# A change to a kernel

A Trainium2 kernel in raw Bass. Each change is traced through the code before it is run; then its result is given, and at the end why.

## The inputs

From the reference program:

~~~python
kernel_name = 'mk_cond_seq_d2_seqx_r2_14f5c3'
~~~

The reference program's inputs, by name, type and shape:

~~~text
x: float32 [2, 2048, 512]
cond_1024: float32 [2, 512]
L0_cond_attention_weights: float32 [512, 16]
L0_cond_temperature: float32 [1, 1, 16]
L0_cond_values: float32 [512, 16, 64]
L0_cond_operator: float32 [1024, 512]
L0_cond_ff1: float32 [1024, 512]
L0_cond_ff1_bias: float32 [1, 1, 512]
L0_cond_ff2: float32 [512, 512]
L0_cond_ff2_bias: float32 [1, 1, 512]
L0_cond_ln_gamma: float32 [512]
L0_cond_ln_beta: float32 [512]
L1_cond_W_ada: float32 [512, 3072]
L1_cond_b_ada: float32 [3072]
L1_cond_Wq: float32 [512, 512]
L1_cond_bq: float32 [512]
L1_cond_Wk: float32 [512, 512]
L1_cond_bk: float32 [512]
L1_cond_Wv: float32 [512, 512]
L1_cond_bv: float32 [512]
L1_cond_Wo: float32 [512, 512]
L1_cond_bo: float32 [512]
L1_cond_W1: float32 [512, 2048]
L1_cond_b1: float32 [2048]
L1_cond_W2: float32 [2048, 512]
L1_cond_b2: float32 [512]
~~~

## The kernel

This version passes the check below. Parts that the changes do not touch are left out, as marked.

~~~python
import numpy as np
from contextlib import ExitStack
import concourse.bass as bass
from concourse import mybir
F32 = mybir.dt.float32
F16 = mybir.dt.float16
ACT = mybir.ActivationFunctionType
ALU = mybir.AluOpType
AX = mybir.AxisListType
RMAX = bass.bass_isa.ReduceOp.max
P = 128
B, S, D = 2, 2048, 512
T = B * S
# ... lines 14 to 18 left out
NCH = T // CH
CPB = S // CH
KD = D // P
KH = HK // P
TPC = CH // P
# ... lines 24 to 29 stand in the diff
        self.nc, self.stack = nc, stack
        self.sems = []
        stack.callback(self.clear_sems)
    def sb(self, name, shape, dt=F32):
        return self.stack.enter_context(self.nc.sbuf_tensor(name, shape, dt))
    def ps(self, name, shape=(P, CH), dt=F32):
        return self.stack.enter_context(self.nc.psum_tensor(name, list(shape), dt))
    def sem(self, name):
        self.sems.append(self.nc.alloc_semaphore(name))
        return self.sems[-1]
    def clear_sems(self):
        if self.sems:
            self.nc.clear_and_free_semaphores(self.sems)
            self.nc.all_engine_barrier()
# ... lines 44 to 46 left out
def combine_moments(nc, dve, stats, mv, diff, stats_done, stats_before, mv_done, mv_before):
# ... lines 48 to 50 left out
    nc.vector.tensor_tensor(mv[:], halves[:, :, 1:3, 0], halves[:, :, 1:3, 1], ALU.add).then_inc(mv_done, 1)
    dve.wait_ge(mv_done, mv_before + 2)
    nc.vector.tensor_tensor(diff[:], diff[:], diff[:], ALU.mult).then_inc(mv_done, 1)
    dve.wait_ge(mv_done, mv_before + 3)
    nc.vector.scalar_tensor_tensor(mv[:, :, 1], diff[:], D / 4, mv[:, :, 1], ALU.mult, ALU.add).then_inc(mv_done, 1)
def bcast_rows(vec, n=P):
    return vec.partition_broadcast(n)
def phase_prepare(nc, a, s, w):
    with ExitStack() as stack:
# ... lines 60 to 83 left out
        gate = m.sb("p_gate", [P, B, TPB, H0])
# ... lines 85 to 91 left out
        ada = m.sb("p_ada", [B, 2, CH])
# ... lines 93 to 157 left out
        def _(sp):
            def load_x(n):
                sp.dma_start(x_tok[:, n % 2], x_v[n // KD, n % KD]).then_inc(x_in[n % 2], 16)
            def store_halves(n, names, tiles, sem):
# ... lines 162 to 175 left out
            sp.dma_start(temp[:], bcast_rows(a["L0_cond_temperature"].rearrange("a b h -> (a b h)"))).then_inc(aw_in, 16)
            load_x(1)
            sp.dma_start(inv_counts[:], bcast_rows(a["c_inv_counts"])).then_inc(consts_in, 16)
            sp.dma_start(counts[:], a["c_counts"]).then_inc(consts_in, 16)
            sp.dma_start(w["sel"][:], a["c_sel"]).then_inc(consts_in, 16)
            for n in range(NU):
# ... lines 182 to 187 left out
                if 2 <= n:
                    sp.wait_ge(ada_done, n - 1)
                    sp.dma_start(s["ada"][:, (n - 2) * CH:(n - 1) * CH], ada[:, n % 2]).then_inc(ada_stored, 16)
# ... lines 191 to 198 left out
            sp.wait_ge(g_stored, 16 * 2 * B)
# ... lines 200 to 203 left out
        def _(pool):
            def load_piece(n):
                pool.dma_start(staged(n), pieces[n][0]).then_inc(w_in[n % 2], 16)
            def load_ada(n):
                pool.dma_start(staged(n), ada_v[n]).then_inc(ada_in[n % 2], 16)
                pool.dma_start(b_ada[:, n % 2], bcast_rows(a["L1_cond_b_ada"][n * CH:(n + 1) * CH], B)).then_inc(ada_in[n % 2], 16)
# ... lines 210 to 217 left out
            pool.dma_start(ff1b[:], a["L0_cond_ff1"][D:2 * D, :].rearrange("(k p) n -> p k n", p=P)).then_inc(oper_in, 16)
# ... lines 219 to 241 left out
        def _(act):
            act.wait_ge(aw_in, 32)
            nc.scalar.activation(aw_hi[:], aw[:], ACT.Identity, scale=WS).then_inc(aw_split, 1)
            nc.scalar.mul(temp[:], temp[:], 1.0 / WS).then_inc(temp_scaled, 1)
# ... lines 246 to 266 left out
            def piece_hi(n):
                act.wait_ge(w_in[n % 2], 16 * (n // 2 + 1))
                nc.scalar.activation(pieces[n][1], staged(n), ACT.Identity, scale=WS).then_inc(w_hi_done, 1)
# ... lines 270 to 287 left out
            for j in range(KH):
                act.wait_ge(of_mm, j + 1)
                nc.scalar.activation(w["of_hi"][:, j], psW[j % 2][:], ACT.Identity, scale=WS).then_inc(of_hi_done, 1)
# ... lines 291 to 297 left out
        def _(dve):
            nc.vector.memset(ones[:], 1.0).then_inc(att_step, 1)
            dve.wait_ge(aw_split, 1)
            nc.vector.scalar_tensor_tensor(aw_lo[:], aw[:], WS, aw_hi[:], ALU.mult, ALU.subtract).then_inc(aw_split, 1)
            dve.wait_ge(att_step, 1)
            def mean(n):
# ... lines 304 to 308 left out
                nc.vector.tensor_tensor_scan(c32[:, r], ones[:, 0:1].to_broadcast([P, S]), xT[:, r], 0.0,
                                             ALU.mult, ALU.add).then_inc(scanned, 1)
# ... lines 311 to 313 left out
                for h in range(2):
                    half = slice(h * S // 2, (h + 1) * S // 2)
                    nc.vector.tensor_tensor(c32[:, r, half], c32[:, r, half], inv_counts[:, half],
                                            ALU.mult).then_inc(meaned, 1)
# ... lines 318 to 331 left out
            def gates(b):
# ... lines 333 to 340 left out
                nc.vector.tensor_tensor(att[:], att[:], temp[:].unsqueeze(1).to_broadcast([P, TPB, H0]),
                                        ALU.mult).then_inc(att_arg, 1)
                dve.wait_ge(att_exp, b + 1)
                nc.vector.tensor_tensor(atc[:], att[:], counts[:].unsqueeze(2).to_broadcast([P, TPB, H0]),
                                        ALU.mult).then_inc(att_step, 1)
# ... lines 346 to 350 left out
                nc.vector.tensor_tensor(gate[:, b], atc[:], att[:], ALU.mult).then_inc(gate_done, 1)
            def piece_lo(n):
                dve.wait_ge(w_hi_done, n + 1)
                nc.vector.scalar_tensor_tensor(pieces[n][2], staged(n), WS, pieces[n][1],
                                               ALU.mult, ALU.subtract).then_inc(w_lo_done, 1)
# ... lines 356 to 394 left out
        def _(pe):
            pe.wait_ge(ident_in, 16)
            def turn(n):
                pe.wait_ge(x_in[n % 2], 16 * (n // 2 + 1))
                for q in range(NQ):
                    if n > 0 or q >= 2:
                        pe.wait_ge(xT_written, 2 * (n * NQ + q - 1))
                    for k in range(QT):
                        last = nc.tensor.transpose(psT[q % 2][:, k * P:(k + 1) * P], x_tok[:, n % 2, q * QT + k, :], ident[:])
                    last.then_inc(x_turned, 1)
# ... lines 405 to 482 left out
def phase_layer0(nc, a, s, w):
    with ExitStack() as stack:
# ... lines 485 to 513 left out
        rows_in = m.sem("l_rows_in")
# ... lines 515 to 518 left out
        init = m.sem("l_init")
# ... lines 520 to 536 left out
        norm_done = m.sem("l_norm_done")
# ... lines 538 to 542 left out
        def _(sp):
# ... lines 544 to 552 left out
            sp.wait_ge(init, 1)
# ... lines 554 to 557 left out
            for t, name in ((b2, "L0_cond_ff2_bias"), (gamma, "L0_cond_ln_gamma"), (beta, "L0_cond_ln_beta")):
                src = a[name] if name != "L0_cond_ff2_bias" else a[name].rearrange("a b n -> (a b n)")
                sp.dma_start(t[:], bcast_rows(src)).then_inc(rows_in, 16)
# ... lines 561 to 575 left out
        def _(pool):
            pool.wait_ge(rows_in, 48)
            def add_bias(r, i):
                pool.wait_ge(x_in[r], 16 * i + 16)
                nc.gpsimd.tensor_tensor(y[:, r], y[:, r], b2[:].unsqueeze(1).to_broadcast([P, TPC, D]),
                                        ALU.add).then_inc(bias_added, 1)
            def add_beta(c, r):
                for t in range(TPC):
                    pool.wait_ge(gamma_done, TPC * c + t + 1)
                    nc.gpsimd.tensor_tensor(y[:, r, t], y[:, r, t], beta[:], ALU.add).then_inc(beta_done, 1)
# ... lines 586 to 594 left out
        def _(act):
            def gates(c, j):
# ... lines 597 to 599 left out
                nc.scalar.activation(gB[:, j % 2], psG[j % 2][:], ACT.Copy, scale=1.0 / WS).then_inc(gB_done, 1)
            def values(c):
                for j in range(2):
                    gates(c, j)
                for j in range(KH):
                    act.wait_ge(a32_done, KH * c + j + 1)
                    nc.scalar.copy(a_hi[:, j], a32[:, j % 2]).then_inc(a_hi_done, 1)
                    if j + 2 < KH:
                        gates(c, j + 2)
            def hidden(c):
                for o in range(KD):
# ... lines 611 to 613 left out
                    bias = w["b1"][:, o, bass.ds(c, 1)]
                    nc.scalar.activation(h32[:, o % 2], psF[o % 2][:], ACT.Relu, bias=bias, scale=1.0 / WS).then_inc(h32_done, 1)
                    nc.scalar.activation(h_hi[:, o], psF[o % 2][:], ACT.Relu, bias=bias, scale=1.0 / WS).then_inc(h_hi_done, 1)
            def norm(c, r):
                act.wait_ge(mv_done, TPC * c + TPC)
                nc.scalar.activation(std[:], mv[:, :, 1], ACT.Sqrt, bias=eps[:], scale=1.0 / D).then_inc(std_done, 1)
                act.wait_ge(nmr_done, c + 1)
                for t in range(TPC):
                    nc.scalar.activation(y[:, r, t], y[:, r, t], ACT.Identity, bias=nmr[:, t:t + 1],
                                         scale=rstd[:, t:t + 1]).then_inc(norm_done, 1)
            act.wait_ge(init, 2)
# ... lines 625 to 637 left out
        def _(dve):
            nc.vector.memset(g[:], 0.0).then_inc(init, 1)
            nc.vector.memset(eps[:], EPS_LN0).then_inc(init, 1)
            def values(c):
                for j in range(KH):
                    dve.wait_ge(gB_done, KH * c + j + 1)
                    if not (isinstance(c, int) and c == 0 and j < 2):
                        dve.wait_ge(a_hi_done, KH * c + j - 1)
                        dve.wait_ge(a_lo_done, KH * c + j - 1)
                    nc.vector.tensor_tensor(a32[:, j % 2], psV[j % 2][:], gB[:, j % 2], ALU.mult).then_inc(a32_done, 1)
                    if j >= 1:
                        low(c, j - 1)
                low(c, KH - 1)
# ... lines 651 to 659 left out
            def norm(c, r):
                dve.wait_ge(bias_added, c + 1)
                for t in range(TPC):
                    dve.wait_ge(f2_mm, TPC * c + t + 1)
                    nc.vector.scalar_tensor_tensor(y[:, r, t], psR[t % 2][:], 1.0 / WS, y[:, r, t],
                                                   ALU.mult, ALU.add).then_inc(res_done, 1)
# ... lines 666 to 672 left out
                nc.vector.scalar_tensor_tensor(nmr[:], mv[:, :, 0], -0.5, rstd[:], ALU.mult, ALU.mult).then_inc(nmr_done, 1)
                for t in range(TPC):
                    dve.wait_ge(norm_done, TPC * c + t + 1)
                    nc.vector.tensor_tensor(y[:, r, t], y[:, r, t], gamma[:], ALU.mult).then_inc(gamma_done, 1)
            dve.wait_ge(rows_in, 48)
# ... lines 678 to 690 left out
        def _(pe):
            def values(c, r, i):
                pe.wait_ge(mats_in[r], 80 * i + 80)
                for j in range(KH):
                    if not (isinstance(c, int) and c == 0 and j < 2):
                        pe.wait_ge(gB_done, KH * c + j - 1)
                        pe.wait_ge(a32_done, KH * c + j - 1)
                    cols = slice(j * P, (j + 1) * P)
                    pe.matmul(psG[j % 2][:], sel[:, j, :], g[:, r, :], start=True, stop=True)
                    split_product(pe, psV[j % 2][:], [(w["val_hi"][:, k, cols], w["val_lo"][:, k, cols], c_hi[:, r, k, :], c_lo[:, r, k, :])
                                                      for k in range(KD)]).then_inc(v_mm, 1)
# ... lines 702 to 732 left out
def phase_qkv(nc, a, s, w):
    with ExitStack() as stack:
# ... lines 735 to 764 left out
        norm_done = m.sem("q_norm_done")
# ... lines 766 to 789 left out
        def _(pool):
            for n in range(2):
                pool.dma_start(stage[:, n], pieces[n][0]).then_inc(stage_in[n], 16)
            for n, (_, hi, lo) in enumerate(pieces):
                pool.wait_ge(stage_in[n % 2], 16 * (n // 2 + 1))
                nc.gpsimd.tensor_scalar(stage[:, n % 2], stage[:, n % 2], WS, None, ALU.mult).then_inc(w64_done, 1)
# ... lines 796 to 838 left out
        def _(act):
            def norm(c, r):
# ... lines 841 to 843 left out
                nc.scalar.activation(std[:], mv[:, :, 1], ACT.Sqrt, bias=eps[:], scale=1.0 / D).then_inc(std_done, 1)
                act.wait_ge(nmr_done, c + 1)
# ... lines 846 to 853 stand in the diff
                    shift, scale = mod_c[:, 0, k, bass.ds(c, 1)], mod_c[:, 1, k, bass.ds(c, 1)]
                    nc.scalar.activation(hT32[:, k % 2], psT[k % 2][:], ACT.Identity, bias=shift, scale=scale).then_inc(h32_done, 1)
                    nc.scalar.activation(h_hi[:, r, k], psT[k % 2][:], ACT.Identity, bias=shift, scale=scale).then_inc(h_hi_done, 1)
            def queries_keys(c, r):
                for j in range(2 * KD):
# ... lines 859 to 861 left out
                    which, o = j // KD, j % KD
# ... lines 863 to 889 stand in the diff
            dve.wait_ge(mod_done, 1)
            for i, one in enumerate((0.0, 1.0)):
                nc.vector.tensor_scalar_add(mod_c[:, i].rearrange("p k (b c) -> p (k b) c", b=B),
                                            mod[:, i].rearrange("p k b -> p (k b)").unsqueeze(2).to_broadcast([P, KD * B, CPB]),
                                            one).then_inc(mod_done, 1)
            def norm(c, r, i):
# ... lines 896 to 902 left out
                if not (isinstance(c, int) and c == 0):
                    dve.wait_ge(norm_done, TPC * c)
                nc.vector.reciprocal(rstd[:], std[:]).then_inc(rstd_done, 1)
                dve.wait_ge(rstd_done, c + 1)
                nc.vector.scalar_tensor_tensor(nmr[:], mv[:, :, 0], -0.5, rstd[:], ALU.mult, ALU.mult).then_inc(nmr_done, 1)
            def modulate(c, r):
                for k in range(KD):
                    dve.wait_ge(h32_done, KD * c + k + 1)
                    dve.wait_ge(h_hi_done, KD * c + k + 1)
                    nc.vector.tensor_tensor(h_lo[:, r, k], hT32[:, k % 2], h_hi[:, r, k], ALU.subtract).then_inc(h_lo_done, 1)
# ... lines 913 to 920 left out
            modulate(0, 0)
            norm(1, 1, 0)
            queries_keys(0, 0)
            modulate(1, 1)
            with dve.Fori(0, NCH // 2 - 1) as i:
                for u in range(2):
# ... lines 927 to 929 left out
                    modulate(c + 1, 1 - r)
# ... lines 931 to 938 stand in the diff
                        pe.wait_ge(h_hi_done, KD * c + k - 1)
                    for t in range(TPC):
                        last = pe.transpose(psT[k % 2][:, t * P:(t + 1) * P], x[:, r, t, k * P:(k + 1) * P], ident[:])
                    last.then_inc(turned, 1)
            def queries_keys(c, r):
                pe.wait_ge(h_lo_done, KD * c + KD)
                for j in range(2 * KD):
                    name, cols = ("wq", "wk")[j // KD], slice(j % KD * P, (j % KD + 1) * P)
                    if not (isinstance(c, int) and c == 0 and j < 4):
                        if j < 4:
                            pe.wait_ge(v_done, TPC * c - TPC + j + 1)
                        else:
# ... lines 951 to 974 stand in the diff
        NH = P // DH
        NI = KD * NCH
        NG = KD * B
        MU = NH * TPC * CPB
# ... lines 979 to 981 left out
        for kt in range(TPB):
            here = min(MU - first_unit, 0 if kt == TPB - 1 else 5 if kt == 2 or kt > 0 and (kt - 1) not in ADDED else 4)
            UNITS.append(range(first_unit, first_unit + here))
            first_unit += here
        assert first_unit == MU
        R3 = 3 * DH
# ... lines 988 to 991 left out
        krows = w["krows"]
        ka = w["qkv"][0:R3, 0:NH]
        qa = m.sb("a_qa", [R3, NH, CH], F16)
        kb = m.sb("a_kb", [P, NH, S], F16)
# ... lines 996 to 999 left out
        parts = m.sb("a_parts", [P, MU])
# ... lines 1001 to 1015 left out
        qa_in = [m.sem(f"a_qa_in{i}") for i in range(2)]
# ... lines 1017 to 1024 stand in the diff
        m16_done = m.sem("a_m16_done")
# ... lines 1026 to 1048 left out
        def _(sp):
# ... lines 1050 to 1053 left out
            def next_qa(n, pair):
                sp.wait_ge(m_mm, MU * (n + 1) + (pair + 1) * MU // 2)
# ... lines 1056 to 1077 left out
            def item(n, g, cc, first=False, last_group=False):
# ... lines 1079 to 1083 left out
                if cc == CPB - 2 and not last_group:
                    for h in range(NH):
                        sp.wait_ge(m_mm, MU * (n + 1) + (h + 1) * MU // NH)
# ... lines 1087 to 1108 left out
            for h in range(NH):
                load_ka(0, h)
# ... lines 1111 to 1116 stand in the diff
                item(cc, 0, cc, first=cc == 0)
            with sp.Fori(1, NG - 1) as g:
# ... lines 1119 to 1125 left out
        def _(pool):
            def item(n):
                for j, kt in enumerate(ADDED[1:]):
# ... lines 1129 to 1132 left out
                        former = probs[:, ADDED[0] % 4]
                    else:
# ... lines 1135 to 1140 stand in the diff
        @block.scalar
        def _(act):
# ... lines 1143 to 1164 left out
            def result(n, slot):
# ... lines 1166 to 1169 left out
                bias = bv[:, group:group + 1] if isinstance(n, int) else bv[:, bass.ds(group, 1)]
                hi = o_hi[:, slot] if isinstance(n, int) else o_hi[:, bass.ds(slot, 1)].rearrange("p a t -> p (a t)")
                nc.scalar.activation(ob32[:], att[:], ACT.Identity, bias=bias).then_inc(ob_done, 1)
                nc.scalar.activation(hi, att[:], ACT.Identity, bias=bias).then_inc(o_hi_done, 1)
            def rows(n):
                act.wait_ge(r_mm, n + 1)
                slot = n % 2
                for h in range(NH):
                    out = qb[R3:P, slot, h] if isinstance(n, int) else qb[R3:P, bass.ds(slot, 1), h].rearrange("p a t -> p (a t)")
# ... lines 1179 to 1200 left out
            result(NI - 1, (NI - 1) % 2)
        @block.vector
# ... lines 1203 to 1211 stand in the diff
                    if u == 0 and not (isinstance(n, int) and n == 0):
                        dve.wait_ge(m16_done, n)
                    nc.vector.reduce_max(parts[:, u:u + 1], psM[u % RING][:], AX.X).then_inc(mx_part, 1)
                if MU - 1 in units:
                    dve.wait_ge(mx_part, MU * n + MU)
                    if not (isinstance(n, int) and n == 0):
                        dve.wait_ge(ml_done, n)
                        dve.wait_ge(r_mm, n)
                    nc.vector.tensor_reduce(m16[:], parts[:].rearrange("p (u k) -> p u k", k=CPB), AX.X, ALU.max).then_inc(m16_done, 1)
                    dve.wait_ge(m16_done, n + 1)
                    nc.vector.tensor_scalar(mcols[:, :, 0], m16[:], -1.0 / WS, None, ALU.mult).then_inc(mh_done, 1)
                    dve.wait_ge(mh_done, n + 1)
                    nc.vector.scalar_tensor_tensor(mcols[:, :, 1], mcols[:, :, 0], -WS, m16[:],
                                                   ALU.mult, ALU.subtract).then_inc(ml_done, 1)
            def reciprocal(n, part):
                cols = slice(part * CH // RZ, (part + 1) * CH // RZ)
                dve.wait_ge(z_out, n + 1)
                nc.vector.reciprocal(rz[:, cols], z32[:, cols]).then_inc(rz_done, 1)
            def normalise(n):
                dve.wait_ge(rz_done, RZ * n + RZ)
                dve.wait_ge(o_out, n + 1)
                nc.vector.tensor_tensor(att[:], o32[:], rz[:], ALU.mult).then_inc(att_done, 1)
# ... lines 1234 to 1259 left out
        def _(pe):
            def scores(n, kt, h):
# ... lines 1262 to 1273 left out
                pe.matmul(psS[unit % RING][:], kb[:, h, kt * P:(kt + 1) * P], q, start=True, stop=True).then_inc(s_mm, 1)
            def maxima(n, units):
                for u in units:
                    h, qt, k = u // (TPC * CPB), u // CPB % TPC, u % CPB
                    if u % (MU // 2) == 0:
                        pe.wait_ge(qa_in[u // (MU // 2)], 48 * n + 48)
                    if u == RING - 1 and not (isinstance(n, int) and n == 0):
                        pe.wait_ge(rows_done, NH * n)
                    if u % (TPC * CPB) == 0:
                        pe.wait_ge(ka_in[h], 48 * (n // CPB) + 48)
                    if u >= RING:
                        pe.wait_ge(mx_part, MU * n + u - RING + 1)
                    pe.matmul(psM[u % RING][:], qa[:, h, qt * P:(qt + 1) * P], ka[:, h, k * CH:(k + 1) * CH],
                              start=True, stop=True).then_inc(m_mm, 1)
# ... lines 1288 to 1294 left out
            def values(n, kt):
                pe.wait_ge(exp_done, NH * (TPB * n + kt + 1))
                if kt == 0 and not (isinstance(n, int) and n == 0):
                    pe.wait_ge(o_out, n)
                for h in range(NH):
                    rows_h = slice(h * DH, (h + 1) * DH)
                    last = pe.matmul(psO[rows_h, :], vb[:, kt, rows_h], probs[:, kt % 4, h], start=kt == 0, stop=kt == TPB - 1)
                return last
# ... lines 1303 to 1320 left out
            def item(n, first=False, last=False):
                for kt in range(TPB):
                    left = list(UNITS[kt])
                    def between(count):
                        if not last:
                            maxima(n + 1, left[:count])
# ... lines 1327 to 1341 left out
                        sum_added(n - 1)
                        between(1)
# ... lines 1344 to 1353 stand in the diff
            item(NI - 1, last=True)
            products(NI - 1, TPB - 1, lambda count: None)
            sum_added(NI - 1)
def phase_feed_forward(nc, a, s, w, out):
    with ExitStack() as stack:
        m = Memory(nc, stack)
        KF = FF // P
        ident = w["ident"]
        x = m.sb("f_x", [P, 2, TPC, D])
        xn = m.sb("f_xn", [P, TPC, D])
# ... lines 1364 to 1368 left out
        g32 = m.sb("f_g32", [P, 2, CH])
# ... lines 1370 to 1377 stand in the diff
        stats = m.sb("f_stats", [P, TPC, 6])
# ... lines 1379 to 1384 left out
        psT = [m.ps(f"f_psT{i}") for i in range(2)]
# ... lines 1386 to 1395 stand in the diff
        bo_added = m.sem("f_bo_added")
# ... lines 1397 to 1405 left out
        norm_done = m.sem("f_norm_done")
# ... lines 1407 to 1415 left out
        y_scaled = m.sem("f_y_scaled")
        y_done = m.sem("f_y_done")
        out_v = out.rearrange("b (c t p) d -> (b c) p t d", p=P, t=TPC)
        ADA = ("shift1", "scale1", "gate1", "shift2", "scale2", "gate2")
        def ada_part(b, name):
            i = ADA.index(name)
            return s["ada"][b, i * D:(i + 1) * D]
        block = stack.enter_context(nc.Block())
        @block.sync
        def _(sp):
            def load_o(c, r):
                for half, t in enumerate((o_hi, o_lo)):
# ... lines 1428 to 1430 left out
            def store(c, r):
# ... lines 1432 to 1441 stand in the diff
            with sp.Fori(0, NCH // 2 - 1) as i:
# ... lines 1443 to 1454 left out
        def _(pool):
            def batch(t, i, c):
                if isinstance(c, int):
                    return t[:, i, c // CPB:c // CPB + 1].to_broadcast([P, TPC, D])
                return t[:, i, bass.ds(c // CPB, 1)].to_broadcast([P, TPC, D])
            def add_bo(c, r, i):
                pool.wait_ge(x_in[r], 16 * i + 16)
                nc.gpsimd.tensor_tensor(x[:, r], x[:, r], batch(gated_bias, 0, c), ALU.add).then_inc(bo_added, 1)
# ... lines 1463 to 1471 stand in the diff
            add_b2(1, 1)
            with pool.Fori(0, NCH // 2 - 1) as i:
# ... lines 1474 to 1477 left out
        def _(act):
            def norm(c, r):
# ... lines 1480 to 1483 left out
                nc.scalar.activation(std[:], mv[:, :, 1], ACT.Sqrt, bias=eps[:], scale=1.0 / D).then_inc(std_done, 1)
                act.wait_ge(nmr_done, c + 1)
                for t in range(TPC):
                    nc.scalar.activation(xn[:, t], x[:, r, t], ACT.Identity, bias=nmr[:, t:t + 1],
                                         scale=rstd[:, t:t + 1]).then_inc(norm_done, 1)
            def modulate(c):
                for k in range(KD):
                    act.wait_ge(turned, KD * c + k + 1)
                    if not (isinstance(c, int) and c == 0 and k < 2):
                        act.wait_ge(h_lo_done, KD * c + k - 1)
                    shift, scale = mod_c[:, 0, k, bass.ds(c, 1)], mod_c[:, 1, k, bass.ds(c, 1)]
                    nc.scalar.activation(hT32[:, k % 2], psT[k % 2][:], ACT.Identity, bias=shift, scale=scale).then_inc(h32_done, 1)
                    nc.scalar.activation(h_hi[:, k], psT[k % 2][:], ACT.Identity, bias=shift, scale=scale).then_inc(h_hi_done, 1)
            def gelus(c):
                for j in range(KF):
# ... lines 1499 to 1501 left out
                    nc.scalar.activation(g32[:, j % 2], psW[j % 2][:], ACT.Gelu, bias=b1[:, j:j + 1], scale=1.0 / WS).then_inc(g32_done, 1)
                    nc.scalar.activation(g_hi[:, j], psW[j % 2][:], ACT.Gelu, bias=b1[:, j:j + 1], scale=1.0 / WS).then_inc(g_hi_done, 1)
# ... lines 1504 to 1517 left out
        def _(dve):
# ... lines 1519 to 1522 left out
            def attention_out(c, r):
                dve.wait_ge(bo_added, c + 1)
                for t in range(TPC):
# ... lines 1526 to 1530 left out
                    nc.vector.tensor_tensor(scaled[:, t % 2], psO[t % 2][:], batch(gates, 0, c), ALU.mult).then_inc(scaled_done, 1)
                    dve.wait_ge(scaled_done, TPC * c + t + 1)
                    nc.vector.tensor_tensor(x[:, r, t], x[:, r, t], scaled[:, t % 2], ALU.add).then_inc(x2_done, 1)
# ... lines 1534 to 1539 left out
                if not (isinstance(c, int) and c == 0):
                    dve.wait_ge(norm_done, TPC * c)
# ... lines 1542 to 1549 stand in the diff
            def gelus(c):
                for j in range(KF):
# ... lines 1552 to 1554 left out
            def outputs(c, r, tiles):
                dve.wait_ge(b2_added, c + 1)
                for t in tiles:
                    dve.wait_ge(w2_mm, TPC * c + t + 1)
                    if isinstance(c, int) and c == 0 and t < 2:
                        dve.wait_ge(x2_done, TPC)
                    else:
                        dve.wait_ge(y_done, TPC * c + t - 1)
                    nc.vector.tensor_tensor(scaled[:, t % 2], psY[t % 2][:], batch(gates, 1, c), ALU.mult).then_inc(y_scaled, 1)
# ... lines 1564 to 1592 stand in the diff
        @block.tensor
        def _(pe):
            def attention_out(c, r, i):
                pe.wait_ge(o_in[r], 32 * i + 32)
                for t in range(TPC):
                    if not (isinstance(c, int) and c == 0 and t < 2):
                        pe.wait_ge(scaled_done, TPC * c + t - 1)
# ... lines 1600 to 1608 stand in the diff
                        last = pe.transpose(psT[k % 2][:, t * P:(t + 1) * P], xn[:, t, k * P:(k + 1) * P], ident[:])
                    last.then_inc(turned, 1)
# ... lines 1611 to 1618 left out
            def contract(c, tiles):
                for t in tiles:
                    if t == 0:
                        pe.wait_ge(g_lo_done, KF * c + KF)
                    if not (isinstance(c, int) and c == 0 and t < 2):
                        pe.wait_ge(y_scaled, TPC * c + t - 1)
                    cols = slice(t * P, (t + 1) * P)
# ... lines 1626 to 1644 stand in the diff
def build(nc, a, out):
    s = {}
# ... lines 1647 to 1649 left out
    s["x1"] = nc.dram_tensor("scr_x1", (NCH, P, TPC, D), F32, kind="Internal").ap()
# ... lines 1651 to 1654 left out
    s["ada"] = nc.dram_tensor("scr_ada", (B, NADA), F32, kind="Internal").ap()
    with ExitStack() as stack:
        m = Memory(nc, stack)
        w = {"ident": m.sb("ident", [P, P])}
        for name, shape in (("mod1", [P, 2, KD, B]), ("mod2", [P, 2, KD, B]), ("bqk", [P, 2, KD]), ("bv", [P, KD]),
                            ("b1_ff", [P, FF // P]), ("krows", [P, 1])):
            w[name] = m.sb("col_" + name, shape)
        with ExitStack() as stack_qkv:
            m_qkv = Memory(nc, stack_qkv)
            w["qkv"] = m_qkv.sb("qkv_weights", [P, 6, KD * D], F16)
            for i, name in enumerate(("wq", "wk", "wv")):
                for j, half in enumerate(("hi", "lo")):
                    w[f"{name}_{half}"] = w["qkv"][:, 2 * i + j].rearrange("p (k n) -> p k n", n=D)
            with ExitStack() as stack_0:
                m_0 = Memory(nc, stack_0)
                for name, shape in (("val", [P, KD, HK]), ("f1", [P, KD, D]), ("f2", [P, KD, D]), ("of", [P, KH, D])):
# ... lines 1671 to 1675 left out
                phase_layer0(nc, a, s, w)
            for name, shape in (("wo", [P, KD, D]), ("w1", [P, KD, FF]), ("w2", [P, FF // P, D])):
# ... lines 1678 to 1685 stand in the diff
       'L1_cond_bv', 'L1_cond_Wo', 'L1_cond_bo', 'L1_cond_W1', 'L1_cond_b1', 'L1_cond_W2', 'L1_cond_b2']
def constants():
# ... lines 1688 to 1692 left out
    krows = np.zeros((P, 1), np.float32)
    krows[3 * DH:3 * DH + 2, 0] = (WS, 1.0)
    count = np.arange(1, S + 1, dtype=np.float32)
    return {"c_ident": np.eye(P, dtype=np.float32), "c_inv_counts": (1.0 / count).astype(np.float32),
            "c_krows": krows, "c_counts": np.ascontiguousarray(count.reshape(TPB, P).T), "c_sel": sel}
def kernel(**inputs):
# ... lines 1699 to 1706 left out
    out = nc.dram_tensor("out", (B, S, D), F32, kind="ExternalOutput").ap()
# ... lines 1708 to 1710 left out
~~~

## The check

Each version is built for the chip and then run in the instruction-level simulator with its race detector on. The run must end, and the outputs must be finite and agree with the reference within bounds. A version can fail by a data race, a semaphore race, a deadlock, NaN or inf, wrong values, a read of memory that it has not written, or a refusal by the build. The simulator fills memory that was never written with NaN and refuses most reads of bytes that still belong to an earlier tile.

## Change 1, to the kernel above

~~~diff
--- before.py
+++ after.py
@@ -24,6 +24,7 @@
 TPB = S // P
 NADA = 6 * D
 WS = 64.0
+HALVES = (range(0, 2), range(2, 4))
 EPS_ATT, EPS_LN0, EPS_LN1 = 1e-30, 1e-6, 1e-5
 class Memory:
     def __init__(self, nc, stack):
@@ -846,8 +847,8 @@
                 for t in range(TPC):
                     nc.scalar.activation(x[:, r, t], x[:, r, t], ACT.Identity, bias=nmr[:, t:t + 1],
                                          scale=rstd[:, t:t + 1]).then_inc(norm_done, 1)
-            def modulate(c, r):
-                for k in range(KD):
+            def modulate(c, r, tiles):
+                for k in tiles:
                     act.wait_ge(turned, KD * c + k + 1)
                     if not (isinstance(c, int) and c == 0 and k < 2):
                         act.wait_ge(h_lo_done, KD * c + k - 1)
@@ -863,27 +864,29 @@
                     bias = bqk[:, which, o:o + 1]
                     nc.scalar.activation(p32[:, j % 2], psQ[j % 4][:], ACT.Identity, bias=bias, scale=1.0 / WS).then_inc(p32_done, 1)
                     nc.scalar.activation(qk_hi[:, r, which, o], psQ[j % 4][:], ACT.Identity, bias=bias, scale=1.0 / WS).then_inc(p_hi_done, 1)
-            def values(c, r):
-                for t in range(TPC):
+            def values(c, r, tiles):
+                for t in tiles:
                     act.wait_ge(proj_mm, NT * c + 2 * KD + t + 1)
                     nc.scalar.activation(v[:, r, t], psQ[(2 * KD + t) % 4][:], ACT.Copy, scale=1.0 / WS).then_inc(v_done, 1)
             norm(0, 0)
             act.wait_ge(mod_done, 3)
-            modulate(0, 0)
+            modulate(0, 0, range(KD))
             norm(1, 1)
             queries_keys(0, 0)
-            modulate(1, 1)
-            values(0, 0)
+            for tiles in HALVES:
+                modulate(1, 1, tiles)
+                values(0, 0, tiles)
             with act.Fori(0, NCH // 2 - 1) as i:
                 for u in range(2):
                     c, r = 2 * i + 1 + u, (1 + u) % 2
                     norm(c + 1, 1 - r)
                     queries_keys(c, r)
-                    modulate(c + 1, 1 - r)
-                    values(c, r)
+                    for tiles in HALVES:
+                        modulate(c + 1, 1 - r, tiles)
+                        values(c, r, tiles)
             act.wait_ge(stored[1], 128 * (NCH // 2 - 1))
             queries_keys(NCH - 1, 1)
-            values(NCH - 1, 1)
+            values(NCH - 1, 1, range(TPC))
         @block.vector
         def _(dve):
             nc.vector.memset(eps[:], EPS_LN1).then_inc(mod_done, 1)
@@ -931,8 +934,8 @@
             queries_keys(NCH - 1, 1)
         @block.tensor
         def _(pe):
-            def turn(c, r):
-                for k in range(KD):
+            def turn(c, r, tiles):
+                for k in tiles:
                     if k == 0:
                         pe.wait_ge(norm_done, TPC * c + TPC)
                     if not (isinstance(c, int) and c == 0 and k < 2):
@@ -951,24 +954,26 @@
                             pe.wait_ge(p_hi_done, 2 * KD * c + j - 3)
                     split_product(pe, psQ[j % 4][:], [(w[name + "_hi"][:, k, cols], w[name + "_lo"][:, k, cols], h_hi[:, r, k, :], h_lo[:, r, k, :])
                                                       for k in range(KD)]).then_inc(proj_mm, 1)
-            def values(c, r):
-                for t in range(TPC):
+            def values(c, r, tiles):
+                for t in tiles:
                     pe.wait_ge(p_hi_done, 2 * KD * c + KD + t + 1)
                     cols = slice(t * P, (t + 1) * P)
                     split_product(pe, psQ[t % 4][:], [(h_hi[:, r, k, cols], h_lo[:, r, k, cols], w["wv_hi"][:, k, :], w["wv_lo"][:, k, :])
                                                       for k in range(KD)]).then_inc(proj_mm, 1)
-            turn(0, 0)
+            turn(0, 0, range(KD))
             queries_keys(0, 0)
-            turn(1, 1)
-            values(0, 0)
+            for tiles in HALVES:
+                turn(1, 1, tiles)
+                values(0, 0, tiles)
             with pe.Fori(0, NCH // 2 - 1) as i:
                 for u in range(2):
                     c, r = 2 * i + 1 + u, (1 + u) % 2
                     queries_keys(c, r)
-                    turn(c + 1, 1 - r)
-                    values(c, r)
+                    for tiles in HALVES:
+                        turn(c + 1, 1 - r, tiles)
+                        values(c, r, tiles)
             queries_keys(NCH - 1, 1)
-            values(NCH - 1, 1)
+            values(NCH - 1, 1, range(TPC))
 def phase_attention(nc, a, s, w):
     with ExitStack() as stack:
         m = Memory(nc, stack)
@@ -1017,8 +1022,12 @@
         qb_in = m.sem("a_qb_in")
         ka_in = [m.sem(f"a_ka_in{i}") for i in range(NH)]
         kb_in = [m.sem(f"a_kb_in{i}") for i in range(4)]
+        rows_in = m.sem("a_rows_in")
+        bias_gated = m.sem("a_bias_gated")
+        gates_scaled = m.sem("a_gates_scaled")
         init = m.sem("a_init")
         ident16_done = m.sem("a_ident16_done")
+        kb_rows = m.sem("a_kb_rows")
         s_mm = m.sem("a_s_mm")
         m_mm = m.sem("a_m_mm")
         mx_part = m.sem("a_mx_part")
@@ -1111,6 +1120,10 @@
             load_qb(0, 0)
             for c in range(CPB):
                 load_kb(0, c)
+            for b in range(B):
+                for i, (part, bias) in enumerate(((2, "L1_cond_bo"), (5, "L1_cond_b2"))):
+                    sp.dma_start(w["gates"][:, i, b], bcast_rows(s["ada"][b, part * D:(part + 1) * D])).then_inc(rows_in, 16)
+                    sp.dma_start(w["gated_bias"][:, i, b], bcast_rows(a[bias])).then_inc(rows_in, 16)
             for pair in range(2):
                 next_qa(-1, pair)
             for cc in range(CPB):
@@ -1135,6 +1148,13 @@
                         pool.wait_ge(added, ADDS * n + j)
                         former = sums[:]
                     nc.gpsimd.tensor_tensor(sums[:], former, probs[:, kt % 4], ALU.add).then_inc(added, 1)
+            nc.gpsimd.memset(kb[R3:P], 0.0).then_inc(kb_rows, 1)
+            pool.wait_ge(kb_rows, 1)
+            nc.gpsimd.tensor_scalar(kb[R3:P], kb[R3:P], krows[R3:P, 0:1], None, ALU.add).then_inc(kb_rows, 1)
+            pool.wait_ge(rows_in, 16 * 4 * B)
+            nc.gpsimd.tensor_tensor(w["gated_bias"][:], w["gated_bias"][:], w["gates"][:], ALU.mult).then_inc(bias_gated, 1)
+            pool.wait_ge(bias_gated, 1)
+            nc.gpsimd.tensor_scalar(w["gates"][:], w["gates"][:], 1.0 / WS, None, ALU.mult).then_inc(gates_scaled, 1)
             item(0)
             with pool.Fori(1, NI) as n:
                 item(n)
@@ -1203,9 +1223,6 @@
         def _(dve):
             nc.vector.memset(ones[:], 1.0).then_inc(init, 1)
             nc.vector.memset(mcols[:], 0.0).then_inc(init, 1)
-            nc.vector.memset(kb[R3:P], 0.0).then_inc(init, 1)
-            dve.wait_ge(init, 3)
-            nc.vector.tensor_scalar(kb[R3:P], kb[R3:P], krows[R3:P, 0:1], None, ALU.add).then_inc(init, 1)
             def maxima(n, units):
                 for u in units:
                     dve.wait_ge(m_mm, MU * n + u + 1)
@@ -1344,10 +1361,11 @@
                     if kt > 0:
                         products(n, kt - 1, between)
                     between(len(left))
-            pe.wait_ge(init, 4)
+            maxima(0, range(MU))
+            pe.wait_ge(init, 2)
             pe.wait_ge(ident16_done, 1)
-            maxima(0, range(MU))
             rows(0)
+            pe.wait_ge(kb_rows, 2)
             item(0, first=True)
             with pe.Fori(1, NI - 1) as n:
                 item(n)
@@ -1370,8 +1388,7 @@
         g_hi = m.sb("f_g_hi", [P, KF, CH], F16)
         g_lo = m.sb("f_g_lo", [P, KF, CH], F16)
         scaled = m.sb("f_scaled", [P, 2, D])
-        gates = m.sb("f_gates", [P, 2, B, D])
-        gated_bias = m.sb("f_gated_bias", [P, 2, B, D])
+        gates, gated_bias = w["gates"], w["gated_bias"]
         b1 = w["b1_ff"]
         mod = w["mod2"]
         mod_c = m.sb("f_mod_c", [P, 2, KD, NCH])
@@ -1386,10 +1403,7 @@
         psW = [m.ps(f"f_psW{i}") for i in range(2)]
         psO = [m.ps(f"f_psO{i}") for i in range(2)]
         psY = [m.ps(f"f_psY{i}") for i in range(2)]
-        rows_in = m.sem("f_rows_in")
         mod_done = m.sem("f_mod_done")
-        bias_gated = m.sem("f_bias_gated")
-        gates_scaled = m.sem("f_gates_scaled")
         x_in = [m.sem(f"f_x_in{i}") for i in range(2)]
         o_in = [m.sem(f"f_o_in{i}") for i in range(2)]
         stored = [m.sem(f"f_stored{i}") for i in range(2)]
@@ -1432,10 +1446,6 @@
                 sp.wait_ge(y_done, TPC * c + TPC)
                 sp.dma_start(out_v[c], x[:, r]).then_inc(stored[r], 16)
             load_o(0, 0)
-            for b in range(B):
-                for i, (gate, bias) in enumerate((("gate1", "L1_cond_bo"), ("gate2", "L1_cond_b2"))):
-                    sp.dma_start(gates[:, i, b], bcast_rows(ada_part(b, gate))).then_inc(rows_in, 16)
-                    sp.dma_start(gated_bias[:, i, b], bcast_rows(a[bias])).then_inc(rows_in, 16)
             load_x(0, 0)
             load_o(1, 1)
             load_x(1, 1)
@@ -1463,9 +1473,6 @@
             def add_b2(c, r):
                 pool.wait_ge(norm_done, TPC * c + TPC)
                 nc.gpsimd.tensor_tensor(x[:, r], x[:, r], batch(gated_bias, 1, c), ALU.add).then_inc(b2_added, 1)
-            pool.wait_ge(rows_in, 128)
-            nc.gpsimd.tensor_tensor(gated_bias[:], gated_bias[:], gates[:], ALU.mult).then_inc(bias_gated, 1)
-            pool.wait_ge(bias_gated, 1)
             add_bo(0, 0, 0)
             add_b2(0, 0)
             add_bo(1, 1, 0)
@@ -1542,8 +1549,8 @@
                 nc.vector.reciprocal(rstd[:], std[:]).then_inc(rstd_done, 1)
                 dve.wait_ge(rstd_done, c + 1)
                 nc.vector.scalar_tensor_tensor(nmr[:], mv[:, :, 0], -0.5, rstd[:], ALU.mult, ALU.mult).then_inc(nmr_done, 1)
-            def modulate(c):
-                for k in range(KD):
+            def modulate(c, tiles):
+                for k in tiles:
                     dve.wait_ge(h32_done, KD * c + k + 1)
                     dve.wait_ge(h_hi_done, KD * c + k + 1)
                     nc.vector.tensor_tensor(h_lo[:, k], hT32[:, k % 2], h_hi[:, k], ALU.subtract).then_inc(h_lo_done, 1)
@@ -1564,29 +1571,29 @@
                     dve.wait_ge(y_scaled, TPC * c + t + 1)
                     nc.vector.tensor_tensor(x[:, r, t], x[:, r, t], scaled[:, t % 2], ALU.add).then_inc(y_done, 1)
             nc.vector.memset(eps[:], EPS_LN1).then_inc(mod_done, 1)
-            dve.wait_ge(rows_in, 128)
             dve.wait_ge(mod_done, 1)
             for i, one in enumerate((0.0, 1.0)):
                 nc.vector.tensor_scalar_add(mod_c[:, i].rearrange("p k (b c) -> p (k b) c", b=B),
                                             mod[:, i].rearrange("p k b -> p (k b)").unsqueeze(2).to_broadcast([P, KD * B, CPB]),
                                             one).then_inc(mod_done, 1)
-            dve.wait_ge(bias_gated, 1)
-            nc.vector.tensor_scalar(gates[:], gates[:], 1.0 / WS, None, ALU.mult).then_inc(gates_scaled, 1)
-            dve.wait_ge(gates_scaled, 1)
             attention_out(0, 0)
-            modulate(0)
+            modulate(0, range(KD))
             gelus(0)
             attention_out(1, 1)
-            outputs(0, 0, range(3))
-            modulate(1)
+            outputs(0, 0, range(2))
+            modulate(1, HALVES[0])
+            outputs(0, 0, range(2, 3))
+            modulate(1, HALVES[1])
             outputs(0, 0, range(3, 4))
             with dve.Fori(0, NCH // 2 - 1) as i:
                 for u in range(2):
                     c = 2 * i + 1 + u
                     gelus(c)
                     attention_out(c + 1, u)
-                    outputs(c, 1 - u, range(3))
-                    modulate(c + 1)
+                    outputs(c, 1 - u, range(2))
+                    modulate(c + 1, HALVES[0])
+                    outputs(c, 1 - u, range(2, 3))
+                    modulate(c + 1, HALVES[1])
                     outputs(c, 1 - u, range(3, 4))
             gelus(NCH - 1)
             outputs(NCH - 1, 1, range(4))
@@ -1600,9 +1607,10 @@
                     cols = slice(t * P, (t + 1) * P)
                     split_product(pe, psO[t % 2][:], [(o_hi[:, r, k, cols], o_lo[:, r, k, cols], w["wo_hi"][:, k, :], w["wo_lo"][:, k, :])
                                                       for k in range(KD)]).then_inc(wo_mm, 1)
-            def turn(c):
-                pe.wait_ge(norm_done, TPC * c + TPC)
-                for k in range(KD):
+            def turn(c, tiles):
+                for k in tiles:
+                    if k == 0:
+                        pe.wait_ge(norm_done, TPC * c + TPC)
                     if not (isinstance(c, int) and c == 0 and k < 2):
                         pe.wait_ge(h_hi_done, KD * c + k - 1)
                     for t in range(TPC):
@@ -1626,19 +1634,23 @@
                     split_product(pe, psY[t % 2][:], [(g_hi[:, k, cols], g_lo[:, k, cols], w["w2_hi"][:, k, :], w["w2_lo"][:, k, :])
                                                       for k in range(KF)]).then_inc(w2_mm, 1)
             attention_out(0, 0, 0)
-            turn(0)
+            turn(0, range(KD))
             expand(0)
             attention_out(1, 1, 0)
-            contract(0, range(3))
-            turn(1)
+            contract(0, range(2))
+            turn(1, HALVES[0])
+            contract(0, range(2, 3))
+            turn(1, HALVES[1])
             contract(0, range(3, 4))
             with pe.Fori(0, NCH // 2 - 1) as i:
                 for u in range(2):
                     c = 2 * i + 1 + u
                     expand(c)
                     attention_out(c + 1, u, i + 1)
-                    contract(c, range(3))
-                    turn(c + 1)
+                    contract(c, range(2))
+                    turn(c + 1, HALVES[0])
+                    contract(c, range(2, 3))
+                    turn(c + 1, HALVES[1])
                     contract(c, range(3, 4))
             expand(NCH - 1)
             contract(NCH - 1, range(4))
@@ -1678,8 +1690,12 @@
                 for half in ("hi", "lo"):
                     w[f"{name}_{half}"] = m_qkv.sb(f"{name}_{half}", shape, F16)
             phase_qkv(nc, a, s, w)
-            phase_attention(nc, a, s, w)
-            phase_feed_forward(nc, a, s, w, out)
+            with ExitStack() as stack_ff:
+                m_ff = Memory(nc, stack_ff)
+                w["gates"] = m_ff.sb("gates", [P, 2, B, D])
+                w["gated_bias"] = m_ff.sb("gated_bias", [P, 2, B, D])
+                phase_attention(nc, a, s, w)
+                phase_feed_forward(nc, a, s, w, out)
 _IN = ['x', 'cond_1024', 'L0_cond_attention_weights', 'L0_cond_temperature', 'L0_cond_values', 'L0_cond_operator',
        'L0_cond_ff1', 'L0_cond_ff1_bias', 'L0_cond_ff2', 'L0_cond_ff2_bias', 'L0_cond_ln_gamma', 'L0_cond_ln_beta',
        'L1_cond_W_ada', 'L1_cond_b_ada', 'L1_cond_Wq', 'L1_cond_bq', 'L1_cond_Wk', 'L1_cond_bk', 'L1_cond_Wv',
~~~

### Trace

1. The hunks, in order.
- `HALVES` is added: `range(0, 2)`, `range(2, 4)`.
- qkv ACT: `modulate` and `values` take `tiles` and are interleaved by halves; psT, psQ, hT32, `turned`, `h_lo_done`, `proj_mm`, `v_done`.
- qkv PE: `turn` and `values` are interleaved the same way; `norm_done`, `h_hi_done`, `p_hi_done`.
- Attention: new semaphores `a_rows_in`, `a_bias_gated`, `a_gates_scaled`, `a_kb_rows`.
- Attention SP: 8 DMAs into `w["gates"]`, `w["gated_bias"]`.
- Attention Pool: takes over the fill of `kb[R3:P]` and the two gate products.
- Attention DVE: loses the `kb` fill and two increments of `init`.
- Attention PE: `maxima(0, ...)` moves ahead of the `init` wait, 4 becomes 2, a `kb_rows` wait is added.
- Feed-forward: the gate tiles come from `w`; three semaphores, the loads and their waits go.
- Feed-forward DVE and PE: `modulate`/`turn` are split around `outputs`/`contract`.
- `build`: `stack_ff` holds both gate tiles across two phases.

2. Constants. `KD = 512 // 128 = 4`. `contract(NCH - 1, range(4))` gives TPC = 4, so CH = 512, NCH = 8, CPB = 4, TPB = 16. HALVES covers both k and t. `NH = P // DH` with R3 = 3·DH below P and head pairs (`MU // 2`) fits DH = 32, NH = 4, R3 = 96, MU = 64; the line defining DH is left out. UNITS agrees: 15 key tiles of at most 5 units cover 64.

3. qkv, can the interleave lock? New PE order for c = 0: turn(1; k 0,1), values(0; t 0,1), turn(1; k 2,3), values(0; t 2,3). ACT follows the same order with `modulate` and `values`.
- turn k = 0, 1 waits `h_hi_done >= 3, 4`, met by modulate(0).
- PE values t = 0, 1 waits `p_hi_done >= 5, 6`; ACT `queries_keys(0, 0)` precedes its modulate(1) and brings it to 8.
- turn k = 2, 3 waits `h_hi_done >= 5, 6`, given by ACT modulate(1; 0,1), which waits `turned >= 5, 6` and `h_lo_done >= 3, 4`.
- ACT modulate(1; 2,3) waits `h_lo_done >= 5, 6`: DVE `modulate(1, 1)` k = 0, 1 needs only `h32_done`, `h_hi_done >= 5, 6`.
- ACT values t waits `proj_mm >= 9 + t`, which PE produces in the matching half.
A middle trip, c = 4: turn(5) waits 19, 20, 21, 22, and PE values waits `p_hi_done >= 37..40`; same shape. The last trip (i = 2, u = 1, c = 6) turns chunk 7, and the tail runs `values(7, 1, range(TPC))` whole. Each counter still has one producer incrementing in the old order, so every wait value names the same instruction. No cycle, and psT[k % 2] and psQ[t] keep their guards.

4. The gate loads. `ADA` lists gate1 at index 2 and gate2 at index 5, matching `part`. Count: B·2·2 = 8 DMAs at 16 each is 128, and Pool waits `16 * 4 * B` = 128, the full total, so partial completions cannot meet it. `s["ada"]` is stored in `phase_prepare`, which ends in `clear_sems` and `all_engine_barrier()`. All of [P, 2, B, D] is written in both tiles. These are plain fp32 copies, legal from SP.

5. Pool, gate products. `gated_bias *= gates` increments `bias_gated`; `pool.wait_ge(bias_gated, 1)` stands before the in-place scaling of `gates`, so the bias uses unscaled gates as before. Nothing waits on `gates_scaled`. Is the last write ordered against the clear and against feed-forward reads? It is issued before `item(0)`, and 32 items follow on Pool. The phase exit closes the Block, then runs `clear_and_free_semaphores` and `all_engine_barrier()`, and the first reads (`add_bo`, DVE `attention_out`) come after that barrier. The earlier phases hand over `w["mod2"]` and `s["ada"]` by this barrier too.

6. Pool, `kb` rows. `memset(kb[R3:P])` increments `kb_rows` to 1, `pool.wait_ge(kb_rows, 1)` orders the `tensor_scalar` add, which brings it to 2. Operands are SBUF, and `kb` and `krows` both start at partition 96. Pool already runs a `tensor_scalar` in qkv, there with an immediate; whether a pointer scalar with an fp16 operand is accepted on GpSimd, the Trainium skill does not say. The reader is `scores`, `kb[:, h, ...]`, inside `item`, now behind `pe.wait_ge(kb_rows, 2)`. `maxima` reads `qa` and `ka`, not `kb`. `load_kb` is left out; it coexisted with the DVE fill before.

7. `init` in attention. DVE now increments it twice, for `ones` and `mcols`; PE waits 2. Are other waits on 3 or 4 left? ACT lines 1143 to 1200 and SP lines are left out, so this cannot be checked there.

8. The removed block held `dve.wait_ge(init, 3)`. Old DVE order: memset `ones`, memset `mcols`, memset `kb`, wait for 3. That wait made DVE see the `mcols` memset complete before any later DVE instruction. The next DVE write to those bytes is in `maxima`: `tensor_scalar(mcols[:, :, 0], m16[:], -1.0 / WS, ...)`, then `mcols[:, :, 1]`. Which wait now orders the memset before it?
- Directly on DVE for n = 0: `m_mm >= u + 1`, `mx_part >= 64`, `m16_done >= 1`. The `ml_done` and `r_mm` waits are skipped for n == 0. None names `init`.
- Through PE: before the change `pe.wait_ge(init, 4)` preceded `maxima(0, range(MU))`, so `m_mm` carried the order. Now `maxima(0, ...)` runs ahead of `pe.wait_ge(init, 2)`; its waits are `qa_in`, `ka_in`, `mx_part`.
- `mx_part` and `m16_done` are completions of later DVE instructions (`reduce_max`, `tensor_reduce`) that do not touch `mcols`.
Both explicit edges are gone. What remains is DVE queue order. The Trainium skill (PSUM — Partial Sum Buffer) states that the VectorE queue is a strict FIFO, and the Trainium skill (VectorE: DVE Perf Modes) reports stale same-engine reads between consecutive instructions, removed by a semaphore or one intervening instruction. Here 64 `reduce_max` and one `tensor_reduce` intervene, and DVE waits twice on their completion. With `m16_done >= 1` from an instruction 65 places later in the same FIFO, the memset is long retired. The DVE prologue calls at lines 1234 to 1259 are left out. The overwrite is ordered by those same-engine completion waits; the residual risk is a detector that demands the memset's own semaphore.

9. `rows(0)` on PE stays behind `init >= 2` and `ident16_done`, so its reads are ordered after the `mcols` memset and after the write of `ident16`. SP's `next_qa(-1, pair)` waits `m_mm >= 32, 64` after the gate DMAs are issued; Pool's wait for `rows_in` therefore cannot block on attention progress.

10. Feed-forward interleave, c = 0. PE: contract t 0,1; turn(1; 0,1); contract t 2 waits `y_scaled >= 1`; turn(1; 2,3) waits `h_hi_done >= 5, 6`; contract t 3 waits `y_scaled >= 2`. DVE: outputs t 0,1 give `y_scaled` = 2; modulate(1; 0,1) gives `h_lo_done` = 6; outputs t 2 waits `w2_mm >= 3`; modulate(1; 2,3) needs ACT k = 2, 3, which waits `turned >= 7, 8` and `h_lo_done >= 5, 6`, already given. `h_lo` and `h_hi` of chunk c are overwritten only after turn(c+1), which PE runs after `expand(c)` and two contracts, reached through `turned`. The `norm_done` wait stays at k == 0. At c = 6 the values shift by 24 and the pattern holds. The removed waits on `rows_in`, `bias_gated`, `gates_scaled` are replaced by the barrier of step 5.

11. Space. The two tiles take 2·2·512·4 = 8192 bytes each, 16 KiB more during attention; feed-forward is unchanged. The attention tile list is mostly left out, so no total can be formed.

12. Weighing. No printed line gives a certain fault. Possible ones, by order met: SBUF overflow or the Pool pointer-scalar form at build, then the `mcols` overwrite of step 8. The riskiest new access is that overwrite, closed by `dve.wait_ge(m16_done, n + 1)` on a later instruction of the same queue. The version is expected to pass.

Verdict before the run: it passes the check (chance of passing: 62 in 100).

### Result

The version failed with a data race.

~~~text
RaceCondition: Serialization hazard (Pool instruction with Q7 core 0 reading SBUF partitions 96-111 then Pool instruction with Q7 core 6 reading SBUF partitions 96-111): the earlier instruction is Pool instruction #121 and engine Pool is only synchronized with Pool instructions through #120 when the current instruction issues; two Q7 cores both reading, or both writing, the same 16 SBUF partitions at the same time can corrupt data and hang the Pool engine (seen on trn2 hardware). Make the Pool engine wait for the earlier instruction's completion before it issues the current one.
Earlier instruction:
I-6363 :  PL TensorScalarPtr wait:S[a_kb_rows]>=1 out=[dt.float16@a_kb_set+786432:[[8192, 32], [1, 8192]]] in=[dt.float16@a_kb_set+786432:[[8192, 32], [1, 8192]], dt.float32@col_krows_set+96:[[1, 32], [1, 1]]] op0=AluOpType.add reverse0=False op1=AluOpType.bypass reverse1=False apply_transpose=False is_tensor_scalar_addr=False is_scalar_tensor_tensor=False is_tensor_tensor_scan=False negate_second_output=False  update:S[a_kb_rows]++1
Current instruction:
I-6365 :  PL TensorTensor wait:S[a_rows_in]>=128 out=[dt.float32@gated_bias_set:[[2048, 128], [1, 2048]]] in=[dt.float32@gated_bias_set:[[2048, 128], [1, 2048]], dt.float32@gates_set:[[2048, 128], [1, 2048]]] op=AluOpType.mult  update:S[a_bias_gated]++1
~~~

## Trying a fix

The message pairs the earlier I-6363, the `tensor_scalar` on `kb[R3:P]` (Pool #121), with the current I-6365, the `gated_bias` multiply. Q7 cores are counted from the operand's start partition, so core 0 serves partitions 96-111 in the add, while core 6 serves them in the 128-partition multiply; cores 1 and 7 likewise meet on 112-127. Change 1 moved the fill to Pool just ahead of the products. `pool.wait_ge(kb_rows, 1)` covers only the memset (#120), and `rows_in` counts DMAs, so nothing awaits the add's own increment to 2. Only PE waits for that. A repair can make Pool wait for `kb_rows >= 2` before the multiply. Putting the products first would need a similar wait. The later printed Pool instructions of this phase start at partition 0.

~~~diff
--- before.py
+++ after.py
@@ -1152,4 +1152,5 @@
             pool.wait_ge(kb_rows, 1)
             nc.gpsimd.tensor_scalar(kb[R3:P], kb[R3:P], krows[R3:P, 0:1], None, ALU.add).then_inc(kb_rows, 1)
+            pool.wait_ge(kb_rows, 2)
             pool.wait_ge(rows_in, 16 * 4 * B)
             nc.gpsimd.tensor_tensor(w["gated_bias"][:], w["gated_bias"][:], w["gates"][:], ALU.mult).then_inc(bias_gated, 1)
~~~

The add raises `kb_rows` to 2 on completion, so the multiply then issues after both 32-partition instructions have ended, and the core mapping cannot overlap. The count is reached by Pool alone, so no deadlock is added, and PE's wait for 2 is unchanged. The remaining risk is a hidden fault: the `mcols` overwrite of step 8, now ordered only through later DVE completions, or a wait in left-out lines. A build refusal is excluded, since the run reached the simulator. Chance of passing: 86 in 100.

The patched version passed the check.

The run confirms that the wait for `kb_rows >= 2` clears the reported pair and that no second fault shows in the check; the patched version was not run on a chip. The patch cures the fault, since the multiply issues after the add has ended. It gives up any overlap of those two Pool instructions and keeps the whole change. The same wait could also stand just after the `rows_in` wait.

## Why change 1 failed

The deciding rule comes from the message: two Q7 cores that both read, or both write, the same 16 partitions at once are a hazard, even when the tensors differ. The Trainium skill (GPSIMD Engine Reference) agrees that consecutive Pool instructions are no barrier between the cores.

Before the change the `kb` fill ran on DVE, so this pair did not exist. The message reports corruption and hangs on trn2 hardware.

The trace in hindsight. Steps 5 and 6 each took half of the new Pool block, and no step visited the seam. Step 6 followed the add only to "The reader is `scores`"; step 5 began at "`gated_bias *= gates` increments `bias_gated`". The unchecked assumption was that Pool instructions on different tensors need no order.

Step 6 had noted the start at partition 96 without asking which cores serve it, and the range widens to all partitions in the next instruction.

Step 12's "No printed line gives a certain fault" was false. The `mcols` overwrite that it ranked riskiest stands unchanged in the patched version, as does the pointer scalar of step 6; the pass settles both for the check only. The message confirms R3 = 96 and NH = 4 (8192 / 2048); the counts of steps 3, 4, 9 and 10 hold.

To carry over. When work moves onto Pool, check each pair of Pool instructions, neighbours or not, that has no wait for the earlier one's completion between them and in which operands that are both read, or both written, overlap in partitions but start at different partitions, here `kb[R3:P]` followed by a 128-partition tile. The check required that Pool wait for the earlier one's completion although the tensors differ; a wait on a DMA count did not supply it.
